# A change to a kernel

A Trainium2 kernel in Tile for eight cores. Each change is traced through the code before it is run; then its result is given, and at the end why.

## The inputs

From the reference program:

~~~python
kernel_name = 'mk_prb_d1_jaxref_r4_a04eaa'
~~~

The reference program's inputs, by name, type and shape, before any split over the cores:

~~~text
L0_attn_hidden_states: bfloat16 [4, 1024, 256]
L0_attn_Wq: bfloat16 [256, 256]
L0_attn_bq: bfloat16 [256]
L0_attn_Wk: bfloat16 [256, 256]
L0_attn_bk: bfloat16 [256]
L0_attn_Wv: bfloat16 [256, 256]
L0_attn_bv: bfloat16 [256]
L0_attn_Wo: bfloat16 [256, 256]
L0_attn_bo: bfloat16 [256]
L0_attn_emb_rel_k: bfloat16 [1, 9, 16]
L0_attn_emb_rel_v: bfloat16 [1, 9, 16]
L0_ffn_gate_w: bfloat16 [256, 8]
L0_ffn_gate_b: bfloat16 [8]
L0_ffn_w1: bfloat16 [8, 256, 1024]
L0_ffn_w3: bfloat16 [8, 256, 1024]
L0_ffn_w2: bfloat16 [8, 1024, 256]
~~~

## The kernel

This version passes the check below. Parts that the changes do not touch are left out, as marked.

~~~python
import ml_dtypes
import numpy as np
import concourse.bass as bass
import concourse.dve_ops as dve_ops
from concourse import mybir
from concourse.bass import IndirectOffsetOnAxis
from concourse.libnrt import PhysicalAddress, logical_to_physical_core_id
from concourse.replica_groups import get_dma_mask_from_physical
BF = mybir.dt.bfloat16
F32 = mybir.dt.float32
I32 = mybir.dt.int32
U32 = mybir.dt.uint32
ALU = mybir.AluOpType
AF = mybir.ActivationFunctionType
AX = mybir.AxisListType
PSUM = bass.MemoryType.PSUM
DRAM = bass.MemoryType.DRAM
ENG = mybir.EngineType
def input_shard_spec():
    return {"L0_attn_hidden_states": (("core_a", "core_b"), None, None)}
def chip_route(node, src, dst):
    ps = logical_to_physical_core_id(src, node)
    pd = logical_to_physical_core_id(dst, node)
    return get_dma_mask_from_physical(ps, pd), PhysicalAddress.from_phys(pd)
def constants():
# ... lines 26 to 31 left out
    selc = np.zeros((128, 4, 4, 16))
# ... lines 33 to 46 left out
    cf = np.concatenate([mq, np.tile(512.0 * np.arange(8), (128, 1)), hm.reshape(128, 8), np.tile(hm64, (1, 1)), np.tile(np.arange(512.0), (128, 1))], 1)
    r, c, m = np.arange(16), np.arange(16), np.arange(9)
    c9 = ((c[None, None] - r[None, :, None] + 4) % 16 == m[:, None, None]).astype(float)
    cv = np.tile(c9[:, :, None, :], (1, 1, 4, 1)).reshape(9, 1024)
# ... lines 51 to 53 left out
def kernel(tc, ins, outs):
    nc = tc.nc
    V, S, G, T, SP = nc.vector, nc.scalar, nc.gpsimd, nc.tensor, nc.sync
# ... lines 57 to 65 left out
    with ExitStack() as ctx:
        def pool(name, bufs=1, **k):
            return ctx.enter_context(tc.tile_pool(name=name, bufs=bufs, **k))
        cst = pool("cst")
        dram = pool("dram", space=DRAM)
        wk = pool("wk", bufs=2)
        pp = pool("pp", bufs=5)
        wA = pool("wA", bufs=4)
        psS = pool("psS", bufs=3, space=PSUM)
        psO = pool("psO", bufs=1, space=PSUM)
        psM = pool("psM", bufs=1, space=PSUM)
        sched = ExitStack()
        sched.enter_context(tc.manual_schedule())
        def ct(shape, dt=BF, name=None):
            return cst.tile(shape, dt, name=name)
        def mbank(shape, dt=F32, name="mb"):
            return psM.tile(shape, dt, name=name, tag="m")
        def sbank(shape, dt=F32, name="sb"):
            return psS.tile(shape, dt, name=name, tag="s")
        cb = ct([128, 948], name="cb")
        S.dma_start(out=cb[:, 0:128], in_=cb_d[:, 0:128])
        ident, bmask = cb[:, 0:128], cb[:, 128:264]
        upp, ones = cb[:, 264:392], cb[:, 392:520]
        selc = cb[:, 520:776].rearrange("p (g m) -> p g m", g=4)
# ... lines 90 to 92 left out
        wq, wk_, wv = (ct([128, 2, 256], name=n) for n in ("wq", "wk_", "wv"))
        def load_w(eng, t, nm):
            eng.dma_start(out=t[:], in_=a[nm][:, :].rearrange("(k p) f -> p k f", p=128))
# ... lines 96 to 102 left out
        cf = ct([128, 534], F32, name="cf")
        bqk = ct([128, 4], name="bqk")
        S.dma_start(out=bqk[:, 0:2], in_=a["bq"][:].rearrange("(g p) -> p g", p=128), allow_slow_non_contiguous=True)
        S.dma_start(out=cf[:, 0:22], in_=cf_d[:, 0:22])
        ek9 = ct([9, 8, 16], name="ek9")
        ekp = a["emb_rel_k"][0, :, :]
        S.dma_start(out=ek9[:], in_=bass.AP(ekp.tensor, ekp.offset, [[16, 9], [0, 8], [1, 16]]))
        c9 = ct([9, 1280], name="c9")
        S.dma_start(out=c9[:, 0:256], in_=c9_d[:, 0:256])
        load_w(S, wk_, "Wk")
        S.dma_start(out=bqk[:, 2:4], in_=a["bk"][:].rearrange("(g p) -> p g", p=128), allow_slow_non_contiguous=True)
# ... lines 114 to 125 left out
        def load_w13(e, z):
            t = wA.tile([128, 2, 1024], BF, name=("w1t", "w3t")[z])
            SP.dma_start(out=t[:], in_=a[("w1", "w3")[z]][e].rearrange("(k p) f -> p k f", p=128))
            wt[e] = wt.get(e, ()) + (t,)
        def load_w2(e):
            w2t = wA.tile([128, 8, 256], BF, name="w2t")
            SP.dma_start(out=w2t[:], in_=a["w2"][e].rearrange("(k p) f -> p k f", p=128))
            wt[e] = wt[e] + (w2t,)
# ... lines 134 to 136 left out
        rs_d = dram.tile([4, 16, 4, 512], BF, name="rs_d")
# ... lines 138 to 145 left out
        y_sb = ct([128, 2, 4, 256], name="y_sb")
# ... lines 147 to 157 left out
        hi = ct([128, 8, 256], name="hi")
        xT = ct([128, 2, 1024], name="xT")
        def stats(ks):
            for k in ks:
                V.bn_stats(out=st[:, k, :], in_=x_sb[:, k, :])
            for k in ks:
                V.bn_aggr(out=mv[:, k, :], in_=st[:, k, :])
        def rstds(k0, k1):
            S.activation(out=lnv[:, k0:k1], in_=mv[:, k0:k1, 1], func=AF.Ln, bias=epst[:])
            S.activation(out=rstd[:, k0:k1], in_=lnv[:, k0:k1], func=AF.Exp, scale=-0.5)
        def normalise(ks, eng):
            for k in ks:
                eng.tensor_scalar(out=hi[:, k, :], in0=x_sb[:, k, :], scalar1=mv[:, k, 0:1], scalar2=rstd[:, k:k + 1], op0=ALU.subtract, op1=ALU.mult)
        def transposes(ks, src, dst, bank):
            n = len(ks)
            ps = bank([128, 2, n * 128], BF, name="trp")
            for i, k in enumerate(ks):
                for d in range(2):
                    T.transpose(out=ps[:, d, i * 128:(i + 1) * 128], in_=src[:, k, d * 128:(d + 1) * 128], identity=ident)
            k0 = ks[0]
            return ps, (dst[:, :, k0 * 128:(k0 + n) * 128])
        qm = ct([128, 2, 2, 512], name="qm")
        kT = ct([128, 2, 1024], name="kT")
        bqkf = ct([128, 4], F32, name="bqkf")
        bqm = ct([128, 1], F32, name="bqm")
        def proj_q(gg, bank, act=False):
            ps = bank([128, 512], name="qps")
            for k in range(2):
                T.matmul(out=ps[:], lhsT=wq[:, k, gg * 128:(gg + 1) * 128], rhs=xT[:, k, 0:512], start=k == 0, stop=k == 1)
            for z in range(2):
                if z and act:
                    S.activation(out=qm[:, gg, z, :], in_=ps[:], func=AF.Identity, bias=bqm[:], scale=cf[:, 1:2])
                else:
                    V.tensor_scalar(out=qm[:, gg, z, :], in0=ps[:], scalar1=bqkf[:, gg:gg + 1], scalar2=cf[:, z:z + 1], op0=ALU.add, op1=ALU.mult)
        def proj_k(gg, c, bank, act):
            ps = bank([128, 512], name="kps")
            for k in range(2):
                T.matmul(out=ps[:], lhsT=wk_[:, k, gg * 128:(gg + 1) * 128], rhs=xT[:, k, c * 512:(c + 1) * 512], start=k == 0, stop=k == 1)
            dst = kT[:, gg, c * 512:(c + 1) * 512]
            if act:
                S.activation(out=dst, in_=ps[:], func=AF.Identity, bias=bqkf[:, 2 + gg:3 + gg])
            else:
                V.tensor_scalar(out=dst, in0=ps[:], scalar1=bqkf[:, 2 + gg:3 + gg], scalar2=None, op0=ALU.add)
        def proj_v(ts, bank=mbank):
            ps = bank([128, len(ts), 256], name="vps")
            for i, t in enumerate(ts):
                for k in range(2):
                    T.matmul(out=ps[:, i, :], lhsT=xT[:, k, t * 128:(t + 1) * 128], rhs=wv[:, k, :], start=(i == 0 and k == 0), stop=k == 1, skip_group_check=True)
            for i, t in enumerate(ts):
                V.tensor_tensor(out=vs[:, t, :, 0:16], in0=ps[:, i, :].rearrange("p (h d) -> p h d", d=16), in1=bvb[:].rearrange("p (h d) -> p h d", d=16), op=ALU.add)
        e2 = ct([128, 256], name="e2")
        ek = ct([128, 2, 16, 4, 16], name="ek")
        def build_ek():
            ps = mbank([128, 256], name="ekps")
            T.matmul(out=ps[:], lhsT=ek9[:].rearrange("m h d -> m (h d)"), rhs=c9[:, 0:256], start=True, stop=True)
            V.tensor_copy(out=e2[:], in_=ps[:])
        def mask_ek(z):
            for g in range(4):
                V.tensor_scalar(out=ek[:, z, :, g, :], in0=e2[:].rearrange("p (r c) -> p r c", c=16), scalar1=cf[:, 10 + 4 * z + g:11 + 4 * z + g], scalar2=None, op0=ALU.mult)
        at_t = {}
        def rel_k(hg, bank=mbank):
            gg, z = hg // 2, hg % 2
            ps = bank([64, 512], name="rsps")
            for r in range(16):
                T.matmul(out=ps[:, r::16], lhsT=ek[:, z, r].rearrange("p g c -> p (g c)"), rhs=qm[:, gg, z, r::16], start=r == 0, stop=True, skip_group_check=True)
            rs = wk.tile([64, 512], BF, name="rs_sb")
            V.tensor_copy(out=rs[:], in_=ps[:])
            SP.dma_start(out=rs_d[hg].rearrange("c g i -> g c i"), in_=rs[:])
            s = rs_d[hg]
            SP.dma_start(out=rsr[hg % 2][:, 4:2052], in_=bass.AP(s.tensor, s.offset, [[0, 8], [2048, 16], [1, 2048]]))
        def rel_mask(hg):
            R = rsr[hg % 2]
            at = wk.tile([128, 4, 4, 136], BF, name="at")
            ate = wk.tile([128, 4, 8], BF, name="ate")
            r4 = R[:, 4:2052].rearrange("p (g i) -> p g i", g=4)
            for z, sl in ((0, r4[:, :, 0:4]), (1, r4[:, :, 508:512])):
                V.tensor_tensor(out=ate[:, :, 4 * z:4 * z + 4], in0=sl, in1=emask[:, 4 * z:4 * z + 4].unsqueeze(1).to_broadcast([128, 4, 4]), op=ALU.mult)
            s = R[:, 0:136]
            V.tensor_tensor(out=at[:], in0=bass.AP(s.tensor, s.offset, [list(s.ap[0]), [512, 4], [128, 4], [1, 136]]),
                            in1=bmask.unsqueeze(1).unsqueeze(1).to_broadcast([128, 4, 4, 136]), op=ALU.mult)
            at_t[hg] = (at, ate)
# ... lines 239 to 244 left out
        V.tensor_copy(out=bqkf[:], in_=bqk[:])
        V.tensor_tensor(out=bqm[:], in0=bqkf[:, 0:1], in1=cf[:, 1:2], op=ALU.mult)
        build_ek()
        ps, dst = transposes([0, 1, 2, 3], hi, xT, sbank)
        S.activation(out=dst[:, 0], in_=ps[:, 0], func=AF.Copy)
        V.tensor_copy(out=dst[:, 1], in_=ps[:, 1])
        normalise([5, 6], G)
        normalise([7, 4], V)
        mask_ek(0)
        proj_q(0, sbank, True)
        ps, dst = transposes([4, 5, 6, 7], hi, xT, sbank)
        rel_k(0)
        S.activation(out=dst[:, 0], in_=ps[:, 0], func=AF.Copy)
        V.tensor_copy(out=dst[:, 1], in_=ps[:, 1])
        proj_k(0, 1, sbank, True)
        proj_k(0, 0, sbank, True)
        SP.dma_start(out=c9[:, 256:1280], in_=c9_d[:, 256:1280])
        ev9 = ct([9, 16], name="ev9")
        SP.dma_start(out=ev9[:], in_=a["emb_rel_v"][0, :, :])
# ... lines 264 to 271 left out
        wo = ct([128, 2, 256], name="wo")
# ... lines 273 to 277 left out
        y_d = dram.tile([4096, 256], BF, name="y_d")
        ev2 = ct([64, 256], name="ev2")
        evt = ct([64, 16, 4, 16], name="evt")
        def build_ev():
            ps = mbank([64, 256], name="evps")
            for r in range(16):
# ... lines 284 to 288 left out
        xr = ct([128, 4, 256], F32, name="xr")
        x32 = xr
        lo = ct([128, 4, 256], name="lo")
        lT = ct([128, 2, 512], name="lT")
        lg = ct([128, 4, 8], F32, name="lg")
        cw = ct([128, 4, 2], F32, name="cw")
        pm = ct([128, 4, 8], F32, name="pm")
        ixu = ct([128, 2, 4], U32, name="ixu")
# ... lines 297 to 299 left out
        posb = ct([128, 5, 8], F32, name="posb")
        def gate_lo():
            for k in range(4):
                G.tensor_scalar(out=x32[:, k, :], in0=x_sb[:, k, :], scalar1=mv[:, k, 0:1], scalar2=rstd[:, k:k + 1], op0=ALU.subtract, op1=ALU.mult)
            for k in range(4):
                G.tensor_tensor(out=lo[:, k, :], in0=x32[:, k, :], in1=hi[:, k, :], op=ALU.subtract)
        def gate_tr():
            ps, dst = transposes([0, 1, 2, 3], lo, lT, mbank)
            V.tensor_copy(out=dst, in_=ps[:])
        def gate_logits():
            lgp = mbank([128, 4, 8], name="lgp")
            for tt in range(4):
                n = 0
                for src in (xT, lT):
                    for k in range(2):
                        T.matmul(out=lgp[:, tt, :], lhsT=src[:, k, tt * 128:(tt + 1) * 128], rhs=gw[:, k, :], start=(tt == 0 and n == 0), stop=n == 3, skip_group_check=True)
                        n += 1
            V.tensor_tensor(out=lg[:], in0=lgp[:], in1=gbb[:].unsqueeze(1).to_broadcast([128, 4, 8]), op=ALU.add)
            mx = ct([128, 4, 8], F32, name="mx")
            mi = ct([128, 4, 8], U32, name="mi")
            for tt in range(4):
                V.max(out=mx[:, tt, :], in_=lg[:, tt, :])
            for tt in range(4):
                V.max_index(out=mi[:, tt, :], in_max=mx[:, tt, :], in_values=lg[:, tt, :])
            mif = ct([128, 4, 2], F32, name="mif")
            V.tensor_copy(out=mif[:], in_=mi[:, :, 0:2])
            for z in range(2):
                V.tensor_tensor(out=oh[:, z], in0=iot[:, 0:8].unsqueeze(1).to_broadcast([128, 4, 8]), in1=mif[:, :, z:z + 1].to_broadcast([128, 4, 8]), op=ALU.is_equal)
            V.tensor_tensor(out=msk[:], in0=oh[:, 0], in1=oh[:, 1], op=ALU.add)
            V.tensor_copy(out=mskb[:], in_=msk[:])
            dl = ct([128, 4], F32, name="dl")
            V.tensor_tensor(out=dl[:], in0=mx[:, :, 1], in1=mx[:, :, 0], op=ALU.subtract)
            ed = ct([128, 4], F32, name="ed")
            S.activation(out=ed[:], in_=dl[:], func=AF.Exp)
            e1 = ct([128, 4], F32, name="e1")
            def late():
                V.tensor_scalar(out=e1[:], in0=ed[:], scalar1=1.0, scalar2=None, op0=ALU.add)
                V.reciprocal(out=cw[:, :, 0], in_=e1[:])
                V.tensor_tensor(out=cw[:, :, 1], in0=cw[:, :, 0], in1=ed[:], op=ALU.mult)
            return late
        cni = ct([1, 3, 8], I32, name="cni")
        def gate_pos():
            pos = mbank([128, 5, 8], name="pos")
            for tt in range(5):
# ... lines 344 to 354 left out
            V.tensor_scalar(out=pm[:], in0=pm[:], scalar1=-1.0, scalar2=None, op0=ALU.add)
        def gate_index():
            ixf = ct([128, 2, 4], F32, name="ixf")
            tmp8 = ct([128, 2, 4, 8], F32, name="tmp8")
# ... lines 359 to 364 left out
        sr = {}
        def load_counts(nm, z):
            e, et = {"pe": (T, ENG.PE), "act": (S, ENG.Activation), "dve": (V, ENG.DVE)}[nm]
            _, vals = nc.values_load_multi_w_load_instructions(cni[0:1, z, :], engines=[et], min_val=1, max_val=512, skip_runtime_bounds_check_because="n is clamped to [1, 512] on DVE")
            for i0 in (0, 4):
                regs = [e.shape_register(z * 8 + i0 + i) for i in range(4)]
                e.move_shape(regs, [[(1, vals[i0 + i])] for i in range(4)])
                for i in range(4):
                    sr[nm, z, i0 + i] = regs[i]
        xgt = {}
        def gather(e):
            dv = sr["dve", 0, e]
            sel = wk.tile([128, 4, 512], BF, name="sel")
            for tt in range(4):
                V.tensor_scalar(out=sel[:, tt, :].shape_from_register(dv), in0=iot.shape_from_register(dv), scalar1=pm[:, tt, e:e + 1], scalar2=None, op0=ALU.is_equal)
            xg = wA.tile([128, 2, 512], BF, name="xg")
            xgt[e] = xg
            def mm():
                dp = sr["pe", 0, e]
                for k in range(2):
                    ps = mbank([128, 512], name="gps")
                    for tt in range(4):
                        T.matmul(out=ps[:].shape_from_register(dp), lhsT=hi[:, tt, k * 128:(k + 1) * 128], rhs=sel[:, tt, :].shape_from_register(dp), start=tt == 0, stop=tt == 3)
                    V.tensor_copy(out=xg[:, k, :].shape_from_register(dv), in_=ps[:].shape_from_register(dv))
            return mm
        class FFN:
            def __init__(self, e, f2):
                self.e, self.f2 = e, f2
            def fill(self):
                dp = sr["pe", 0, self.e]
                w1t, w3t = wt[self.e][:2]
                self.p2 = []
                for ft in (2 * self.f2, 2 * self.f2 + 1):
                    p2 = sbank([128, 2, 512], name="hps")
                    for z, w in enumerate((w1t, w3t)):
                        for k in range(2):
                            T.matmul(out=p2[:, z, :].shape_from_register(dp), lhsT=w[:, k, ft * 128:(ft + 1) * 128], rhs=xgt[self.e][:, k, :].shape_from_register(dp), start=k == 0, stop=k == 1)
                    self.p2.append(p2)
            def act(self):
                da, dv = sr["act", 0, self.e], sr["dve", 0, self.e]
                for i, p2 in enumerate(self.p2):
                    sl = wk.tile([128, 512], BF, name="sl")
                    S.activation(out=sl[:].shape_from_register(da), in_=p2[:, 0, :].shape_from_register(da), func=AF.Silu)
                    V.custom_op(dve_ops.TENSOR_MUL_SAT, out=hT[self.e % 4][:, 2 * self.f2 + i, :].shape_from_register(dv), in0=p2[:, 1, :].shape_from_register(dv),
                                in1=sl[:].shape_from_register(dv), s0=3.38e38, s1=-3.38e38)
            def post(self):
                pass
        def y_half(e, hf):
            h, w2t = hT[e % 4], wt[e][2]
            ps = mbank([128, 2, 256], name="yps")
            for i in range(2):
                s_ = 2 * hf + i
                z = (0, 1, 2, 2)[s_]
                for ft in range(8):
                    o_, r_ = ps[:, i, :], w2t[:, ft, :]
                    if z:
                        o_, r_ = o_.shape_from_register(sr["pe", z, e]), r_.shape_from_register(sr["pe", z, e])
                    T.matmul(out=o_, lhsT=h[:, ft, s_ * 128:(s_ + 1) * 128], rhs=r_, start=i == 0 and ft == 0, stop=ft == 7, skip_group_check=True)
                o_, i_ = y_sb[:, e % 2, s_, :], ps[:, i, :]
                if z:
                    o_, i_ = o_.shape_from_register(sr["dve", z, e]), i_.shape_from_register(sr["dve", z, e])
                V.tensor_copy(out=o_, in_=i_)
            if hf:
                if e < 4:
                    load_w2(e + 4)
                SP.dma_start(out=y_d[e * 512:(e + 1) * 512, :].rearrange("(s p) d -> p s d", p=128), in_=y_sb[:, e % 2])
        On = ct([128, 4, 256], name="On")
        rec = ct([128, 4, 4, 4], F32, name="rec")
        aT = ct([128, 2, 512], name="aT")
        O_t, pb_t, us_t = {}, {}, {}
        def win(t):
            w0, w1 = max(0, 128 * t - 4), min(512, 128 * t + 132)
            return w0, w1, w0 - (128 * t - 4)
        class Attn:
            def __init__(self, hg, t, first, last):
                self.hg, self.t, self.first, self.last = hg, t, first, last
                self.mid, self.end = [], []
            def fill(self):
                hg, t = self.hg, self.t
                gg, z = hg // 2, hg % 2
                self.S = [sbank([128, 2, 512], name="s_ps") for _ in range(2)]
                if t <= 4:
                    at, ate = at_t[hg]
                    for g in range(4):
                        bank = self.S[g // 2][:, g % 2, :]
                        if t < 4:
                            w0, w1, o = win(t)
                            T.matmul(out=bank[:, w0:w1], lhsT=ident, rhs=at[:, g, t, o:o + w1 - w0], start=True, stop=False, skip_group_check=True)
                        else:
                            T.matmul(out=bank[:, 0:4], lhsT=ident, rhs=ate[:, g, 0:4], start=True, stop=False, skip_group_check=True)
                            T.matmul(out=bank[:, 508:512], lhsT=ident, rhs=ate[:, g, 4:8], start=False, stop=False, skip_group_check=True)
                for g in range(4):
                    T.matmul(out=self.S[g // 2][:, g % 2, :], lhsT=kT[32 * g:32 * g + 32, gg, t * 128:(t + 1) * 128], rhs=qm[32 * g:32 * g + 32, gg, z, :],
                             start=t > 4, stop=True, tile_position=(32 * g, 0), skip_group_check=True)
            def act(self):
                hg, t = self.hg, self.t
                self.P = []
                if t <= 4 and hg not in pb_t:
                    pb_t[hg] = (wk.tile([128, 4, 4, 10, 16], BF, name="pb"), wk.tile([128, 4, 8], BF, name="pbe"))
                for u in range(2):
                    P = pp.tile([128, 2, 512], BF, name="P")
                    Pn = P[:].rearrange("p s (r m) -> p s m r", m=32)
                    S.activation(out=Pn, in_=self.S[u][:].rearrange("p s (m r) -> p s m r", r=16), func=AF.Exp)
                    self.P.append(P)
                    gs = slice(2 * u, 2 * u + 2)
                    E = V if u or hg == 3 else G
                    if t < 4:
                        m0, m1 = max(0, 8 * t - 1), min(32, 8 * t + 9)
                        o = m0 - (8 * t - 1)
                        n = m1 - m0
                        E.tensor_tensor(out=pb_t[hg][0][:, gs, t, o:o + n, :], in0=Pn[:, :, m0:m1, :], in1=bwide[:, o:o + n, :].unsqueeze(1).to_broadcast([128, 2, n, 16]), op=ALU.mult)
                    elif t == 4:
                        for z in range(2):
                            E.tensor_tensor(out=pb_t[hg][1][:, gs, 4 * z:4 * z + 4], in0=Pn[:, :, 31 * z, 12 * z:12 * z + 4],
                                            in1=emask[:, 4 * z:4 * z + 4].unsqueeze(1).to_broadcast([128, 2, 4]), op=ALU.mult)
            def post(self):
                hg, t = self.hg, self.t
                gg, z = hg // 2, hg % 2
                if self.first:
                    O_t[hg] = psO.tile([128, 4, 4, 17], F32, name="O", tag="o")
                O = O_t[hg]
                for u in range(2):
                    for s in range(2):
                        g = 2 * u + s
                        for tt in range(4):
                            T.matmul(out=O[:, tt, g, :], lhsT=self.P[u][:, s, tt * 128:(tt + 1) * 128], rhs=vs[:, t, 8 * gg + 2 * g + z, :],
                                     start=(self.first and g == 0 and tt == 0), stop=self.last, skip_group_check=True)
                    if u == 0:
                        for f in self.mid:
                            f()
                for f in self.end:
                    f()
                if self.last:
                    finish(hg)
        def u_mm(hg):
            ups = mbank([64, 512], name="ups")
            pb, pbe = pb_t[hg]
            n = 0
            for g in range(4):
                for t in range(4):
                    w0, w1, o = win(t)
                    T.matmul(out=ups[:, w0:w1], lhsT=selc[:, g, :], rhs=pb[:, g, t].rearrange("p m r -> p (m r)")[:, 12 + o:12 + o + w1 - w0], start=n == 0, stop=True, skip_group_check=True)
                    n += 1
                for z in range(2):
                    T.matmul(out=ups[:, 508 * z:508 * z + 4], lhsT=selc[:, g, :], rhs=pbe[:, g, 4 * z:4 * z + 4], start=False, stop=True, skip_group_check=True)
            us = wk.tile([64, 512], BF, name="us")
            V.tensor_copy(out=us[:], in_=ups[:])
            us_t[hg] = us
        def relv_mm(hg):
            O, us = O_t[hg], us_t[hg]
            for r in range(16):
                rr = r % 4
                T.matmul(out=O[32 * rr:32 * rr + 32, r // 4, :, 0:16], lhsT=us[:, r::16], rhs=evt[:, r].rearrange("p g d -> p (g d)"),
                         start=False, stop=True, tile_position=(0, 32 * rr), skip_group_check=True)
        def finish(hg):
            O = O_t[hg]
            V.reciprocal(out=rec[:, :, hg, :], in_=O[:, :, :, 16])
            V.tensor_tensor(out=On[:, :, hg * 64:hg * 64 + 64].rearrange("p t (h d) -> p t h d", d=16), in0=O[:, :, :, 0:16],
                            in1=rec[:, :, hg, :].unsqueeze(3).to_broadcast([128, 4, 4, 16]), op=ALU.mult)
        def o_transpose(gg, bank=mbank):
            ps = bank([128, 512], BF, name="ot")
            for tt in range(4):
                T.transpose(out=ps[:, tt * 128:(tt + 1) * 128], in_=On[:, tt, gg * 128:(gg + 1) * 128], identity=ident)
            V.tensor_copy(out=aT[:, gg, :].rearrange("p (m r) -> p r m", r=16), in_=ps[:].rearrange("p (r m) -> p r m", m=32))
        def wo_first():
            for k2 in range(2):
                ps = mbank([128, 2, 256], name="wops")
                for i in range(2):
                    k = 2 * k2 + i
                    T.matmul(out=ps[:, i, :], lhsT=aT[:, 0, k * 128:(k + 1) * 128], rhs=wo[:, 0, :], start=i == 0, stop=True, skip_group_check=True)
                V.tensor_tensor(out=xr[:, 2 * k2:2 * k2 + 2, :], in0=ps[:], in1=xr[:, 2 * k2:2 * k2 + 2, :], op=ALU.add)
        def xr_init():
            for k in range(4):
                G.tensor_tensor(out=xr[:, k, :], in0=x_sb[:, k, :], in1=bob[:], op=ALU.add)
        yg = ct([128, 2, 4, 256], name="yg")
        def combine_gather():
            for tt in range(4):
                for z in range(2):
                    G.indirect_dma_start(out=yg[:, z, tt, :], out_offset=None, in_=y_d[:, :], in_offset=IndirectOffsetOnAxis(ap=ixu[:, z, tt:tt + 1], axis=0))
        def combine_add():
            for tt in range(4):
                for z in range(2):
                    V.scalar_tensor_tensor(out=xr[:, tt, :], in0=yg[:, z, tt, :], scalar=cw[:, tt, z:z + 1], in1=xr[:, tt, :], op0=ALU.mult, op1=ALU.add)
        orders = [[5, 6, 4, 0, 1, 2, 3, 7]] + [list(range(8))] * 3
        steps = []
        for hg in range(4):
            for i, t in enumerate(orders[hg]):
                steps.append(Attn(hg, t, i == 0, i == 7))
        box = {}
        def put(n, *fs):
            steps[n].end.extend(fs)
        proj_v([5, 6])
        put(0, lambda: proj_v([4, 0]), gate_lo, lambda: rel_mask(0))
        put(1, lambda: proj_v([1, 2]), lambda: mask_ek(1))
        put(2, lambda: proj_v([3, 7]), lambda: rel_k(1))
        put(3, gate_tr)
        put(4, lambda: box.update(late=gate_logits()))
        put(5, gate_pos, lambda: box["late"](), build_ev)
        put(6, lambda: rel_mask(1), lambda: load_counts("dve", 0), lambda: proj_q(1, mbank))
        steps[7].mid.append(lambda: u_mm(0))
        put(7, lambda: relv_mm(0), lambda: box.update(g0=gather(0)))
        put(8, lambda: load_counts("pe", 0), lambda: box["g0"](), lambda: box.update(g1=gather(1)), xr_init)
        put(9, lambda: box["g1"](), lambda: box.update(g2=gather(2)), lambda: proj_k(1, 0, mbank, False))
        put(10, lambda: box["g2"](), lambda: box.update(g3=gather(3)), lambda: load_counts("act", 0))
        put(11, lambda: box["g3"](), lambda: rel_k(2), lambda: proj_k(1, 1, mbank, False))
        for hg in (1, 2, 3):
            put(8 * hg + 5, lambda hg=hg: u_mm(hg))
            put(8 * hg + 6, lambda hg=hg: relv_mm(hg))
        put(12, lambda: load_counts("pe", 1), lambda: load_counts("dve", 1), lambda: box.update(g=gather(4)), lambda: y_half(0, 0))
        put(13, lambda: box["g"](), lambda: load_counts("pe", 2), lambda: load_counts("dve", 2), lambda: y_half(0, 1), lambda: box.update(g=gather(5)))
        put(14, lambda: rel_mask(2), lambda: box["g"](), lambda: y_half(1, 0), lambda: box.update(g=gather(6)))
        put(15, lambda: box["g"](), lambda: y_half(1, 1), lambda: box.update(g=gather(7)))
        put(16, lambda: box["g"](), lambda: y_half(2, 0), lambda: o_transpose(0), gate_index)
        put(17, lambda: y_half(2, 1), lambda: rel_k(3), lambda: y_half(3, 0))
        put(18, wo_first, lambda: y_half(3, 1))
        for j, n in enumerate((19, 19, 20, 20, 21, 22, 23, 23)):
            put(n, lambda j=j: y_half(4 + j // 2, j % 2))
        put(20, lambda: rel_mask(3))
        put(24, combine_gather)
        put(30, combine_add)
        items = []
        for n, st_ in enumerate(steps):
            items.append(st_)
            if n in (11, 17):
                c = 0 if n == 11 else 4
                items += [FFN(e, f) for e in range(c, c + 4) for f in range(4)]
        items[0].fill()
        for i, it in enumerate(items):
            it.act()
            if i + 1 < len(items):
                items[i + 1].fill()
            it.post()
            if isinstance(it, FFN) and it.e < 4 and it.f2 == 3:
                load_w13(it.e + 4, 0)
                load_w13(it.e + 4, 1)
        mine = ct([128, 4, 256], name="mine")
        every = hall[:, 0:2].rearrange("p e f n -> p (e f n)").rearrange("p (r k d) -> p r k d", r=8, k=4)
        o_transpose(1)
        wp = sbank([128, 4, 256], name="wp")
        for k in range(4):
            T.matmul(out=wp[:, k, :], lhsT=aT[:, 1, k * 128:(k + 1) * 128], rhs=wo[:, 1, :], start=k % 2 == 0, stop=True, skip_group_check=True)
        for k2 in range(2):
            V.tensor_tensor(out=mine[:, 2 * k2:2 * k2 + 2, :], in0=wp[:, 2 * k2:2 * k2 + 2, :], in1=xr[:, 2 * k2:2 * k2 + 2, :], op=ALU.add)
        sched.close()
        of = out[:, :, :].rearrange("b l d -> (b l) d").rearrange("(r k p) d -> r p k d", r=8, p=128)
        with tc.collective(replica_groups=[list(range(8))], shared_outs=[every], sems=2) as cc:
            for arm in tc.SwitchCoreId(engines=[ENG.Pool, ENG.SP], n=256):
# ... lines 612 to 614 left out
                if rank == 0:
                    SP.dma_start(out=of[0], in_=mine[:])
                    cc.wait_entry_barrier(synchronizes=[every])
                    for k2 in range(2):
                        ks = slice(2 * k2, 2 * k2 + 2)
                        n = sum(chip_route(node, base + r, base)[0].bit_count() for r in range(1, 8))
                        cc.wait_inc(cc.sems[k2], n, acquire=[every[:, :, ks]])
                        for k in (2 * k2, 2 * k2 + 1):
                            SP.dma_start(out=of[1:8, :, k, :].rearrange("r p d -> p r d"), in_=every[:, 1:8, k])
# ... lines 624 to 629 left out
~~~

## The check

Each version is built for the chip and then run in the instruction-level simulator with its race detector on. The run must end, and the outputs must be finite and agree with the reference within bounds. A version can fail by a data race, a semaphore race, a deadlock, NaN or inf, wrong values, a read of memory that it has not written, or a refusal by the build. The simulator fills memory that was never written with NaN and refuses most reads of bytes that still belong to an earlier tile. Tile gives a tile its slot at its first write; tiles of one tag take their slots in the order in which the code first writes them, while other ready work may be reordered; a deadlock over slots is found when the kernel is built.

## Change 1, to the kernel above

~~~diff
--- before.py
+++ after.py
@@ -69,7 +69,7 @@
         cst = pool("cst")
         dram = pool("dram", space=DRAM)
         wk = pool("wk", bufs=2)
-        pp = pool("pp", bufs=5)
+        pp = pool("pp", bufs=6)
         wA = pool("wA", bufs=4)
         psS = pool("psS", bufs=3, space=PSUM)
         psO = pool("psO", bufs=1, space=PSUM)
@@ -78,8 +78,19 @@
         sched.enter_context(tc.manual_schedule())
         def ct(shape, dt=BF, name=None):
             return cst.tile(shape, dt, name=name)
+        mis = psM.tile([128, 512], F32, name="mis")
+        turn = [0]
         def mbank(shape, dt=F32, name="mb"):
-            return psM.tile(shape, dt, name=name, tag="m")
+            n = int(np.prod(shape[1:]))
+            turn[0] ^= 1
+            v = mis[0:shape[0], 256 * turn[0]:256 * turn[0] + 256]
+            if dt == BF:
+                v = v.bitcast(BF)
+            assert n <= v.shape[1], shape
+            v = v[:, 0:n]
+            if len(shape) == 3:
+                v = v.rearrange("p (a b) -> p a b", b=shape[2])
+            return v
         def sbank(shape, dt=F32, name="sb"):
             return psS.tile(shape, dt, name=name, tag="s")
         cb = ct([128, 948], name="cb")
@@ -180,24 +191,25 @@
         kT = ct([128, 2, 1024], name="kT")
         bqkf = ct([128, 4], F32, name="bqkf")
         bqm = ct([128, 1], F32, name="bqm")
-        def proj_q(gg, bank, act=False):
-            ps = bank([128, 512], name="qps")
+        def proj_q(gg, bank, act=False, c0=0, n=512):
+            ps = bank([128, n], name="qps")
+            cs = slice(c0, c0 + n)
             for k in range(2):
-                T.matmul(out=ps[:], lhsT=wq[:, k, gg * 128:(gg + 1) * 128], rhs=xT[:, k, 0:512], start=k == 0, stop=k == 1)
+                T.matmul(out=ps[:], lhsT=wq[:, k, gg * 128:(gg + 1) * 128], rhs=xT[:, k, cs], start=k == 0, stop=k == 1)
             for z in range(2):
                 if z and act:
-                    S.activation(out=qm[:, gg, z, :], in_=ps[:], func=AF.Identity, bias=bqm[:], scale=cf[:, 1:2])
+                    S.activation(out=qm[:, gg, z, cs], in_=ps[:], func=AF.Identity, bias=bqm[:], scale=cf[:, 1:2])
                 else:
-                    V.tensor_scalar(out=qm[:, gg, z, :], in0=ps[:], scalar1=bqkf[:, gg:gg + 1], scalar2=cf[:, z:z + 1], op0=ALU.add, op1=ALU.mult)
-        def proj_k(gg, c, bank, act):
-            ps = bank([128, 512], name="kps")
+                    V.tensor_scalar(out=qm[:, gg, z, cs], in0=ps[:], scalar1=bqkf[:, gg:gg + 1], scalar2=cf[:, z:z + 1], op0=ALU.add, op1=ALU.mult)
+        def proj_k(gg, bank, act, c0, n=512):
+            ps = bank([128, n], name="kps")
+            cs = slice(c0, c0 + n)
             for k in range(2):
-                T.matmul(out=ps[:], lhsT=wk_[:, k, gg * 128:(gg + 1) * 128], rhs=xT[:, k, c * 512:(c + 1) * 512], start=k == 0, stop=k == 1)
-            dst = kT[:, gg, c * 512:(c + 1) * 512]
+                T.matmul(out=ps[:], lhsT=wk_[:, k, gg * 128:(gg + 1) * 128], rhs=xT[:, k, cs], start=k == 0, stop=k == 1)
             if act:
-                S.activation(out=dst, in_=ps[:], func=AF.Identity, bias=bqkf[:, 2 + gg:3 + gg])
+                S.activation(out=kT[:, gg, cs], in_=ps[:], func=AF.Identity, bias=bqkf[:, 2 + gg:3 + gg])
             else:
-                V.tensor_scalar(out=dst, in0=ps[:], scalar1=bqkf[:, 2 + gg:3 + gg], scalar2=None, op0=ALU.add)
+                V.tensor_scalar(out=kT[:, gg, cs], in0=ps[:], scalar1=bqkf[:, 2 + gg:3 + gg], scalar2=None, op0=ALU.add)
         def proj_v(ts, bank=mbank):
             ps = bank([128, len(ts), 256], name="vps")
             for i, t in enumerate(ts):
@@ -217,11 +229,13 @@
         at_t = {}
         def rel_k(hg, bank=mbank):
             gg, z = hg // 2, hg % 2
-            ps = bank([64, 512], name="rsps")
-            for r in range(16):
-                T.matmul(out=ps[:, r::16], lhsT=ek[:, z, r].rearrange("p g c -> p (g c)"), rhs=qm[:, gg, z, r::16], start=r == 0, stop=True, skip_group_check=True)
             rs = wk.tile([64, 512], BF, name="rs_sb")
-            V.tensor_copy(out=rs[:], in_=ps[:])
+            n = 512 if bank is sbank else 256
+            for c0 in range(0, 512, n):
+                ps = bank([64, n], name="rsps")
+                for r in range(16):
+                    T.matmul(out=ps[:, r::16], lhsT=ek[:, z, r].rearrange("p g c -> p (g c)"), rhs=qm[:, gg, z, c0 + r:c0 + n:16], start=r == 0, stop=True, skip_group_check=True)
+                V.tensor_copy(out=rs[:, c0:c0 + n], in_=ps[:])
             SP.dma_start(out=rs_d[hg].rearrange("c g i -> g c i"), in_=rs[:])
             s = rs_d[hg]
             SP.dma_start(out=rsr[hg % 2][:, 4:2052], in_=bass.AP(s.tensor, s.offset, [[0, 8], [2048, 16], [1, 2048]]))
@@ -253,11 +267,11 @@
         mask_ek(0)
         proj_q(0, sbank, True)
         ps, dst = transposes([4, 5, 6, 7], hi, xT, sbank)
-        rel_k(0)
+        rel_k(0, sbank)
         S.activation(out=dst[:, 0], in_=ps[:, 0], func=AF.Copy)
         V.tensor_copy(out=dst[:, 1], in_=ps[:, 1])
-        proj_k(0, 1, sbank, True)
-        proj_k(0, 0, sbank, True)
+        proj_k(0, sbank, True, 512)
+        proj_k(0, sbank, True, 0)
         SP.dma_start(out=c9[:, 256:1280], in_=c9_d[:, 256:1280])
         ev9 = ct([9, 16], name="ev9")
         SP.dma_start(out=ev9[:], in_=a["emb_rel_v"][0, :, :])
@@ -304,8 +318,9 @@
             for k in range(4):
                 G.tensor_tensor(out=lo[:, k, :], in0=x32[:, k, :], in1=hi[:, k, :], op=ALU.subtract)
         def gate_tr():
-            ps, dst = transposes([0, 1, 2, 3], lo, lT, mbank)
-            V.tensor_copy(out=dst, in_=ps[:])
+            for h_ in range(2):
+                ps, dst = transposes([2 * h_, 2 * h_ + 1], lo, lT, mbank)
+                V.tensor_copy(out=dst, in_=ps[:])
         def gate_logits():
             lgp = mbank([128, 4, 8], name="lgp")
             for tt in range(4):
@@ -330,9 +345,9 @@
             dl = ct([128, 4], F32, name="dl")
             V.tensor_tensor(out=dl[:], in0=mx[:, :, 1], in1=mx[:, :, 0], op=ALU.subtract)
             ed = ct([128, 4], F32, name="ed")
-            S.activation(out=ed[:], in_=dl[:], func=AF.Exp)
             e1 = ct([128, 4], F32, name="e1")
             def late():
+                S.activation(out=ed[:], in_=dl[:], func=AF.Exp)
                 V.tensor_scalar(out=e1[:], in0=ed[:], scalar1=1.0, scalar2=None, op0=ALU.add)
                 V.reciprocal(out=cw[:, :, 0], in_=e1[:])
                 V.tensor_tensor(out=cw[:, :, 1], in0=cw[:, :, 0], in1=ed[:], op=ALU.mult)
@@ -371,7 +386,7 @@
                 e.move_shape(regs, [[(1, vals[i0 + i])] for i in range(4)])
                 for i in range(4):
                     sr[nm, z, i0 + i] = regs[i]
-        xgt = {}
+        xgt, selt = {}, {}
         def gather(e):
             dv = sr["dve", 0, e]
             sel = wk.tile([128, 4, 512], BF, name="sel")
@@ -379,14 +394,26 @@
                 V.tensor_scalar(out=sel[:, tt, :].shape_from_register(dv), in0=iot.shape_from_register(dv), scalar1=pm[:, tt, e:e + 1], scalar2=None, op0=ALU.is_equal)
             xg = wA.tile([128, 2, 512], BF, name="xg")
             xgt[e] = xg
-            def mm():
-                dp = sr["pe", 0, e]
+            selt[e] = sel
+        class Gather:
+            def __init__(self, e):
+                self.e = e
+            def fill(self):
+                e = self.e
+                dp, dv = sr["pe", 0, e], sr["dve", 0, e]
+                ps = sbank([128, 2, 512], name="gps")
                 for k in range(2):
-                    ps = mbank([128, 512], name="gps")
                     for tt in range(4):
-                        T.matmul(out=ps[:].shape_from_register(dp), lhsT=hi[:, tt, k * 128:(k + 1) * 128], rhs=sel[:, tt, :].shape_from_register(dp), start=tt == 0, stop=tt == 3)
-                    V.tensor_copy(out=xg[:, k, :].shape_from_register(dv), in_=ps[:].shape_from_register(dv))
-            return mm
+                        T.matmul(out=ps[:, k, :].shape_from_register(dp), lhsT=hi[:, tt, k * 128:(k + 1) * 128], rhs=selt[e][:, tt, :].shape_from_register(dp), start=tt == 0, stop=tt == 3)
+                for k in range(2):
+                    V.tensor_copy(out=xgt[e][:, k, :].shape_from_register(dv), in_=ps[:, k, :].shape_from_register(dv))
+                if e % 4 < 2:
+                    gather(e + 2)
+            def act(self):
+                pass
+            def post(self, mid):
+                for f in mid:
+                    f()
         class FFN:
             def __init__(self, e, f2):
                 self.e, self.f2 = e, f2
@@ -407,24 +434,23 @@
                     S.activation(out=sl[:].shape_from_register(da), in_=p2[:, 0, :].shape_from_register(da), func=AF.Silu)
                     V.custom_op(dve_ops.TENSOR_MUL_SAT, out=hT[self.e % 4][:, 2 * self.f2 + i, :].shape_from_register(dv), in0=p2[:, 1, :].shape_from_register(dv),
                                 in1=sl[:].shape_from_register(dv), s0=3.38e38, s1=-3.38e38)
-            def post(self):
-                pass
-        def y_half(e, hf):
+            def post(self, mid):
+                for f in mid:
+                    f()
+        def y_tile(e, s_):
             h, w2t = hT[e % 4], wt[e][2]
-            ps = mbank([128, 2, 256], name="yps")
-            for i in range(2):
-                s_ = 2 * hf + i
-                z = (0, 1, 2, 2)[s_]
-                for ft in range(8):
-                    o_, r_ = ps[:, i, :], w2t[:, ft, :]
-                    if z:
-                        o_, r_ = o_.shape_from_register(sr["pe", z, e]), r_.shape_from_register(sr["pe", z, e])
-                    T.matmul(out=o_, lhsT=h[:, ft, s_ * 128:(s_ + 1) * 128], rhs=r_, start=i == 0 and ft == 0, stop=ft == 7, skip_group_check=True)
-                o_, i_ = y_sb[:, e % 2, s_, :], ps[:, i, :]
+            z = (0, 1, 2, 2)[s_]
+            ps = mbank([128, 256], name="yps")
+            for ft in range(8):
+                o_, r_ = ps[:], w2t[:, ft, :]
                 if z:
-                    o_, i_ = o_.shape_from_register(sr["dve", z, e]), i_.shape_from_register(sr["dve", z, e])
-                V.tensor_copy(out=o_, in_=i_)
-            if hf:
+                    o_, r_ = o_.shape_from_register(sr["pe", z, e]), r_.shape_from_register(sr["pe", z, e])
+                T.matmul(out=o_, lhsT=h[:, ft, s_ * 128:(s_ + 1) * 128], rhs=r_, start=ft == 0, stop=ft == 7, skip_group_check=True)
+            o_, i_ = y_sb[:, e % 2, s_, :], ps[:]
+            if z:
+                o_, i_ = o_.shape_from_register(sr["dve", z, e]), i_.shape_from_register(sr["dve", z, e])
+            V.tensor_copy(out=o_, in_=i_)
+            if s_ == 3:
                 if e < 4:
                     load_w2(e + 4)
                 SP.dma_start(out=y_d[e * 512:(e + 1) * 512, :].rearrange("(s p) d -> p s d", p=128), in_=y_sb[:, e % 2])
@@ -438,7 +464,7 @@
         class Attn:
             def __init__(self, hg, t, first, last):
                 self.hg, self.t, self.first, self.last = hg, t, first, last
-                self.mid, self.end = [], []
+                self.pre, self.mid, self.end = [], [], []
             def fill(self):
                 hg, t = self.hg, self.t
                 gg, z = hg // 2, hg % 2
@@ -477,7 +503,7 @@
                         for z in range(2):
                             E.tensor_tensor(out=pb_t[hg][1][:, gs, 4 * z:4 * z + 4], in0=Pn[:, :, 31 * z, 12 * z:12 * z + 4],
                                             in1=emask[:, 4 * z:4 * z + 4].unsqueeze(1).to_broadcast([128, 2, 4]), op=ALU.mult)
-            def post(self):
+            def post(self, mid):
                 hg, t = self.hg, self.t
                 gg, z = hg // 2, hg % 2
                 if self.first:
@@ -490,25 +516,28 @@
                             T.matmul(out=O[:, tt, g, :], lhsT=self.P[u][:, s, tt * 128:(tt + 1) * 128], rhs=vs[:, t, 8 * gg + 2 * g + z, :],
                                      start=(self.first and g == 0 and tt == 0), stop=self.last, skip_group_check=True)
                     if u == 0:
-                        for f in self.mid:
+                        for f in mid:
                             f()
-                for f in self.end:
-                    f()
                 if self.last:
+                    relv_mm(hg)
                     finish(hg)
         def u_mm(hg):
-            ups = mbank([64, 512], name="ups")
             pb, pbe = pb_t[hg]
-            n = 0
-            for g in range(4):
-                for t in range(4):
-                    w0, w1, o = win(t)
-                    T.matmul(out=ups[:, w0:w1], lhsT=selc[:, g, :], rhs=pb[:, g, t].rearrange("p m r -> p (m r)")[:, 12 + o:12 + o + w1 - w0], start=n == 0, stop=True, skip_group_check=True)
-                    n += 1
-                for z in range(2):
-                    T.matmul(out=ups[:, 508 * z:508 * z + 4], lhsT=selc[:, g, :], rhs=pbe[:, g, 4 * z:4 * z + 4], start=False, stop=True, skip_group_check=True)
             us = wk.tile([64, 512], BF, name="us")
-            V.tensor_copy(out=us[:], in_=ups[:])
+            for hf in range(2):
+                ups = mbank([64, 256], name="ups")
+                n = 0
+                for g in range(4):
+                    for t in range(4):
+                        w0, w1, o = win(t)
+                        c0, c1 = max(w0, 256 * hf), min(w1, 256 * hf + 256)
+                        if c0 >= c1:
+                            continue
+                        T.matmul(out=ups[:, c0 - 256 * hf:c1 - 256 * hf], lhsT=selc[:, g, :], rhs=pb[:, g, t].rearrange("p m r -> p (m r)")[:, 12 + o + c0 - w0:12 + o + c1 - w0],
+                                 start=n == 0, stop=True, skip_group_check=True)
+                        n += 1
+                    T.matmul(out=ups[:, 252 * hf:252 * hf + 4], lhsT=selc[:, g, :], rhs=pbe[:, g, 4 * hf:4 * hf + 4], start=False, stop=True, skip_group_check=True)
+                V.tensor_copy(out=us[:, 256 * hf:256 * hf + 256], in_=ups[:])
             us_t[hg] = us
         def relv_mm(hg):
             O, us = O_t[hg], us_t[hg]
@@ -526,77 +555,110 @@
             for tt in range(4):
                 T.transpose(out=ps[:, tt * 128:(tt + 1) * 128], in_=On[:, tt, gg * 128:(gg + 1) * 128], identity=ident)
             V.tensor_copy(out=aT[:, gg, :].rearrange("p (m r) -> p r m", r=16), in_=ps[:].rearrange("p (r m) -> p r m", m=32))
-        def wo_first():
-            for k2 in range(2):
-                ps = mbank([128, 2, 256], name="wops")
-                for i in range(2):
-                    k = 2 * k2 + i
-                    T.matmul(out=ps[:, i, :], lhsT=aT[:, 0, k * 128:(k + 1) * 128], rhs=wo[:, 0, :], start=i == 0, stop=True, skip_group_check=True)
-                V.tensor_tensor(out=xr[:, 2 * k2:2 * k2 + 2, :], in0=ps[:], in1=xr[:, 2 * k2:2 * k2 + 2, :], op=ALU.add)
+        def wo_first(k):
+            ps = mbank([128, 256], name="wops")
+            T.matmul(out=ps[:], lhsT=aT[:, 0, k * 128:(k + 1) * 128], rhs=wo[:, 0, :], start=True, stop=True, skip_group_check=True)
+            V.tensor_tensor(out=xr[:, k, :], in0=ps[:], in1=xr[:, k, :], op=ALU.add)
         def xr_init():
             for k in range(4):
                 G.tensor_tensor(out=xr[:, k, :], in0=x_sb[:, k, :], in1=bob[:], op=ALU.add)
-        yg = ct([128, 2, 4, 256], name="yg")
+        yg = [lo, lT[:].rearrange("p k (a d) -> p (k a) d", d=256)]
         def combine_gather():
             for tt in range(4):
                 for z in range(2):
-                    G.indirect_dma_start(out=yg[:, z, tt, :], out_offset=None, in_=y_d[:, :], in_offset=IndirectOffsetOnAxis(ap=ixu[:, z, tt:tt + 1], axis=0))
+                    G.indirect_dma_start(out=yg[z][:, tt, :], out_offset=None, in_=y_d[:, :], in_offset=IndirectOffsetOnAxis(ap=ixu[:, z, tt:tt + 1], axis=0))
         def combine_add():
             for tt in range(4):
                 for z in range(2):
-                    V.scalar_tensor_tensor(out=xr[:, tt, :], in0=yg[:, z, tt, :], scalar=cw[:, tt, z:z + 1], in1=xr[:, tt, :], op0=ALU.mult, op1=ALU.add)
-        orders = [[5, 6, 4, 0, 1, 2, 3, 7]] + [list(range(8))] * 3
+                    V.scalar_tensor_tensor(out=xr[:, tt, :], in0=yg[z][:, tt, :], scalar=cw[:, tt, z:z + 1], in1=xr[:, tt, :], op0=ALU.mult, op1=ALU.add)
+        orders = [[5, 6, 7, 0, 1, 2, 3, 4]] + [list(range(8))] * 3
         steps = []
         for hg in range(4):
             for i, t in enumerate(orders[hg]):
                 steps.append(Attn(hg, t, i == 0, i == 7))
         box = {}
-        def put(n, *fs):
-            steps[n].end.extend(fs)
-        proj_v([5, 6])
-        put(0, lambda: proj_v([4, 0]), gate_lo, lambda: rel_mask(0))
-        put(1, lambda: proj_v([1, 2]), lambda: mask_ek(1))
-        put(2, lambda: proj_v([3, 7]), lambda: rel_k(1))
-        put(3, gate_tr)
-        put(4, lambda: box.update(late=gate_logits()))
-        put(5, gate_pos, lambda: box["late"](), build_ev)
-        put(6, lambda: rel_mask(1), lambda: load_counts("dve", 0), lambda: proj_q(1, mbank))
-        steps[7].mid.append(lambda: u_mm(0))
-        put(7, lambda: relv_mm(0), lambda: box.update(g0=gather(0)))
-        put(8, lambda: load_counts("pe", 0), lambda: box["g0"](), lambda: box.update(g1=gather(1)), xr_init)
-        put(9, lambda: box["g1"](), lambda: box.update(g2=gather(2)), lambda: proj_k(1, 0, mbank, False))
-        put(10, lambda: box["g2"](), lambda: box.update(g3=gather(3)), lambda: load_counts("act", 0))
-        put(11, lambda: box["g3"](), lambda: rel_k(2), lambda: proj_k(1, 1, mbank, False))
+        fl = {}
+        def put(n, where, f, *args):
+            fl.setdefault((n, where), []).append(lambda: f(*args))
+        gate_lo()
+        proj_v([5])
+        proj_v([6])
+        for n, where, t in ((0, "mid", 7), (0, "end", 0), (1, "mid", 1), (1, "end", 2), (2, "mid", 3), (2, "end", 4)):
+            put(n, where, proj_v, [t])
+        put(0, "end", mask_ek, 1)
+        put(1, "end", rel_mask, 0)
+        put(2, "end", rel_k, 1)
+        put(3, "mid", gate_tr)
+        put(4, "mid", lambda: box.update(late=gate_logits()))
+        put(5, "mid", build_ev)
+        put(5, "end", gate_pos)
+        put(6, "pre", proj_q, 1, mbank, False, 0, 256)
+        put(6, "mid", proj_q, 1, mbank, False, 256, 256)
+        put(6, "end", rel_mask, 1)
+        put(6, "end", lambda: box["late"]())
+        put(6, "end", load_counts, "dve", 0)
+        put(7, "mid", proj_k, 1, mbank, False, 0, 256)
+        put(7, "end", proj_k, 1, mbank, False, 256, 256)
+        put(8, "pre", u_mm, 0)
+        put(8, "end", load_counts, "pe", 0)
+        put(9, "pre", proj_k, 1, mbank, False, 512, 256)
+        put(9, "mid", proj_k, 1, mbank, False, 768, 256)
+        put(9, "end", xr_init)
+        for e in range(2):
+            put(10 + e, "end", gather, e)
+            put(18 + e, "end", gather, 4 + e)
+        put(10, "mid", rel_k, 2)
+        put(10, "end", load_counts, "act", 0)
+        put(11, "mid", load_counts, "pe", 1)
+        put(11, "end", load_counts, "dve", 1)
         for hg in (1, 2, 3):
-            put(8 * hg + 5, lambda hg=hg: u_mm(hg))
-            put(8 * hg + 6, lambda hg=hg: relv_mm(hg))
-        put(12, lambda: load_counts("pe", 1), lambda: load_counts("dve", 1), lambda: box.update(g=gather(4)), lambda: y_half(0, 0))
-        put(13, lambda: box["g"](), lambda: load_counts("pe", 2), lambda: load_counts("dve", 2), lambda: y_half(0, 1), lambda: box.update(g=gather(5)))
-        put(14, lambda: rel_mask(2), lambda: box["g"](), lambda: y_half(1, 0), lambda: box.update(g=gather(6)))
-        put(15, lambda: box["g"](), lambda: y_half(1, 1), lambda: box.update(g=gather(7)))
-        put(16, lambda: box["g"](), lambda: y_half(2, 0), lambda: o_transpose(0), gate_index)
-        put(17, lambda: y_half(2, 1), lambda: rel_k(3), lambda: y_half(3, 0))
-        put(18, wo_first, lambda: y_half(3, 1))
-        for j, n in enumerate((19, 19, 20, 20, 21, 22, 23, 23)):
-            put(n, lambda j=j: y_half(4 + j // 2, j % 2))
-        put(20, lambda: rel_mask(3))
-        put(24, combine_gather)
-        put(30, combine_add)
+            put(8 * hg + 6, "pre", u_mm, hg)
+        put(12, "pre", load_counts, "pe", 2)
+        put(12, "pre", load_counts, "dve", 2)
+        put(14, "end", rel_mask, 2)
+        put(17, "pre", o_transpose, 0)
+        for k in range(4):
+            put(18 + k // 2, ("pre", "end")[k % 2], wo_first, k)
+        put(16, "pre", rel_k, 3)
+        put(20, "end", rel_mask, 3)
+        for j in range(32):
+            e, s_ = j // 4, j % 4
+            n, w = (12 + j // 2, ("mid", "end")[j % 2]) if e < 4 else (20 + (j - 16) // 3, ("pre", "mid", "end")[(j - 16) % 3])
+            put(n, w, y_tile, e, s_)
+        put(19, "end", gate_index)
+        put(25, "end", combine_gather)
+        put(31, "end", combine_add)
         items = []
         for n, st_ in enumerate(steps):
-            items.append(st_)
-            if n in (11, 17):
+            items.append((n, st_))
+            if n in (11, 19):
                 c = 0 if n == 11 else 4
-                items += [FFN(e, f) for e in range(c, c + 4) for f in range(4)]
-        items[0].fill()
-        for i, it in enumerate(items):
+                items += [(None, Gather(e)) for e in (c, c + 1)]
+                for e in range(c, c + 4):
+                    items += [(None, FFN(e, f)) for f in range(4)]
+                    if e < c + 2:
+                        items.append((None, Gather(e + 2)))
+        items[0][1].fill()
+        prev = None
+        for i, (n, it) in enumerate(items):
             it.act()
             if i + 1 < len(items):
-                items[i + 1].fill()
-            it.post()
+                items[i + 1][1].fill()
+            for f in fl.get((n, "pre"), ()):
+                f()
+            mid = fl.get((n, "mid"), ())
+            if prev is not None:
+                prev.post(mid)
+            else:
+                for f in mid:
+                    f()
+            for f in fl.get((n, "end"), ()):
+                f()
+            prev = it
             if isinstance(it, FFN) and it.e < 4 and it.f2 == 3:
                 load_w13(it.e + 4, 0)
                 load_w13(it.e + 4, 1)
+        prev.post(())
         mine = ct([128, 4, 256], name="mine")
         every = hall[:, 0:2].rearrange("p e f n -> p (e f n)").rearrange("p (r k d) -> p r k d", r=8, k=4)
         o_transpose(1)
~~~

### Trace

1. The hunks in order.
 - `pp` goes from 5 to 6 bufs.
 - The `psM` tag "m" gives way to one tile `mis` [128,512] F32, handed out in 256-column halves.
 - `proj_q`, `proj_k`, `rel_k`, `gate_tr`, `u_mm`, `wo_first` and `y_tile` are cut to fit a half.
 - `ed`'s Exp moves into `late`.
 - `gather` splits into a sel part and a class `Gather` using `sbank`.
 - `post` takes `mid` and runs one item late; `relv_mm` moves into the last `post`.
 - `yg` aliases `lo` and `lT`.
 - The first head group's order and the whole placement table change.

2. Space. PSUM: `psS` is 3 x 4 KiB = 6 banks, `psO` 1, and `mis` is 128 x 2 KiB, 1 bank, so 8 of 8 as before. SBUF: +2 KiB for one more P, -4 KiB for `yg`. This closes.

3. Does every `mbank` request fit? F32 requests: `ekps` 256, `vps` [128,1,256], `rsps` 256, `lgp` 32, `pos` 40, `evps` 256, `ups` 256, `yps` 256, `wops` 256. BF requests: the `gate_tr` bank is [128,2,256] = 512 and `ot` is 512, against 256 F32 bitcast to 512 BF. `proj_q` and `proj_k` on `mbank` pass n=256. `assert n <= v.shape[1]` holds for all. `rel_k(0, sbank)` keeps 512 in an `sbank` slot.

4. Can a start in one half damage the other half? The Trainium skill's PSUM page says `first_mm` clears bits over the whole 2 KiB bank on the written quadrants, leaving data alone. Damage therefore needs a group still open in the other half. Each `mbank` user issues all its matmuls in one run: `proj_v` k=0,1; `y_tile` ft 0..7; `u_mm` one half wholly before the next `mbank`; `gate_logits` 16 in a row. The mid callbacks split only the O accumulation, which sits in the `psO` bank. The order on PE is program order, so finished data stays intact and no open sum is lost.
 `build_ev` and `gate_pos` are partly left out; nothing is concluded from their hidden lines.

5. Can PE write half 1 while VectorE reads half 0? That would be a bank collision. Both views belong to one tile, `mis`, and Tile serializes any same-bank pair of two engines within a tensor. Reuse of a half is an overlap of the same bytes and is ordered too. It costs time, not correctness.

6. `u_mm` by hand.
 - hf=0: t=0 gives 0..132, t=1 124..256, t=2 252..256, t=3 (380..512) is skipped.
 - hf=1: t=0 (0..132) is skipped; t=1 gives 256..260, local 0..4, and carries start with n==0; t=2 gives 256..388; t=3 380..512.
 - Source for t=1, hf=1: 12+0+(256-124)=144, which is column 112+144=256 of the P window. Correct.
 - `pbe`: hf=0 goes to 0..4, hf=1 to local 252..256, global 508..512.
 All 256 columns get a first write with the bit clear, then adds. Closed.

7. `rel_k` halves: `qm[..., c0+r:c0+256:16]` has 16 columns against `ps[:, r::16]` with 16. Both halves of `rs` are copied before the DMA. Closed.

8. Placement, hg 0 order 5,6,7,0,1,2,3,4. `at_t[0]` is set at 1 end; t=0 is item 3, filled in iteration 2. `vs`: item i posts in iteration i+1; t=7 is needed at iteration 3 and written at 0 mid, where `prev is None` still runs mid; t=4 is needed at 8 and written at 2 end. `rel_mask(1)` at 6 end precedes the fill of item 8 in iteration 7; `rel_mask(2)` at 14 end precedes 15; `rel_mask(3)` at 20 end precedes 23. `kT[:,1]` is complete at 9 mid, `qm[:,1]` at 6 mid, with first use in `rel_k(2)` at 10 and Attn 16's fill in 15.

9. `us_t[0]`: item 7 (t=4) writes `pbe` in its act; `u_mm(0)` is at 8 pre, before `prev.post` of item 7 calls `relv_mm(0)`. For hg=3, `u_mm` is at 30 pre and the post runs after the loop, before `o_transpose(1)`. `O` of hg 1 is first written in iteration 9, after `finish(0)` in 8. `o_transpose(0)` at 17 pre follows `finish(1)` in 16. `evt` comes from 5 mid, before 8.

10. P slots: when item i+1 acts, item i holds 2 and i+1 takes 2, so 4 of 6 are live. `psS`: act consumes both S tiles before the next fill. Both close without a wait on later code.

11. The sel slots deserve a trace, with `wk` bufs=2. `gather(0)` is at 10 end. In iteration 11 `items[12][1].fill()` runs Gather(0), which ends with `gather(2)`; only after that does 11 end run `gather(1)`. The write order is 0,2,1,3. sel0 takes slot A, sel2 slot B. sel1 takes A after Gather(0)'s matmuls, already issued. Gather(1).fill in iteration 12 reads sel1, then writes sel3.
 Question: does sel3 wait on sel2? sel2 is read only by Gather(2), behind FFN(0). A strict rotation would hand sel3 slot B, and VectorE would stall ahead of the FFN(0) multiplies that PE needs: a deadlock. Tile allocates from a free pool, though, and A is released by Gather(1)'s matmuls, issued just before. sel3 gets A, B stays with sel2, and Gather(2) and Gather(3) read their own data. The second round, 4,6,5,7, is the same. It closes on the free pool, and is the most delicate point.

12. `xg`: its slot comes at the `tensor_copy` in `Gather.fill`, order 0,1,2,3, with 4 bufs. Gather(4) reuses xg0 after FFN(0..3). Registers: dve 0 at 6 end, pe 0 at 8 end, act 0 at 10 end, pe 1 at 11 mid, dve 1 at 11 end, pe 2 and dve 2 at 12 pre; the first `y_tile` is at 12 mid and uses z=2 at 13.

13. `y_tile`: j=0..15 covers 12 mid to 19 end, before FFN(4) overwrites `hT[0]`. j=16 is at 20 pre, after all FFN acts; j=31 gives 20+5=25 pre; `combine_gather` is at 25 end. `load_w2(e+4)` runs at s_==3, first in step 13, and `wt[4]` already has two entries from `load_w13`. The old w2 tile's last matmul is already issued.

14. `yg` alias: `lo` is last read by `gate_tr` (3 mid) and `lT` by `gate_logits` (4 mid); the indirect DMA writes come at 25. `lT` viewed as "p (k a) d" is contiguous [128,4,256]. `xr_init` at 9 overwrites `x32` after `gate_lo`. `late` at 6 end computes `ed` before reading it; `cw` is used at 31. `gate_index` is left out; it runs at 19, before its `ixu` is used.

15. Engine legality: `Gather` copies PSUM on VectorE, GpSimd touches only SBUF, and transposes write BF views of even unit-step runs, which the Trainium skill's PSUM page gives as landing at their own addresses.

16. Weighing: no certain fault was found. The riskiest new accesses are the shared bank `mis`, closed by contiguous groups and same-tensor bank ordering, and the sel order 0,2,1,3, closed by the freed slot A. The forecast is a pass, with a slot deadlock as the main remaining doubt.

Verdict before the run: it passes the check (chance of passing: 70 in 100).

### Result

The version passed the check.

## Why change 1 passed

A near version deadlocked:

~~~text
concourse.bass_interp.DeadlockException: Deadlock detected!
Tile w2t_2032 (needed by I-2033, InstDMACopy from kernel.py::143) is waiting for a slot of tag 'w2t' (without tag= or offset=, a tile's tag is its name) of pool 'wA' (bufs=4); all of that tag's slots are held by w2t_1595, w2t_1730, w2t_1908, w2t_301.
Tile sel_1954 (needed by I-1955, InstTensorScalarPtr from kernel.py::394) is waiting for a slot of tag 'sel' (without tag= or offset=, a tile's tag is its name) of pool 'wk' (bufs=2); all of that tag's slots are held by sel_1831, sel_1893.
If the tiles on a line above must be live at the same time, raise bufs= for their tag or give some of them another tag.
[cut]
~~~

From that version to this one:

~~~diff
--- before.py
+++ after.py
@@ -408,4 +408,6 @@
                 for k in range(2):
                     V.tensor_copy(out=xgt[e][:, k, :].shape_from_register(dv), in_=ps[:, k, :].shape_from_register(dv))
+                if e % 4 < 2:
+                    gather(e + 2)
             def act(self):
                 pass
@@ -603,7 +605,7 @@
         put(9, "mid", proj_k, 1, mbank, False, 768, 256)
         put(9, "end", xr_init)
-        for e in range(4):
-            put(8 + e, "end", gather, e)
-            put(16 + e, "end", gather, 4 + e)
+        for e in range(2):
+            put(10 + e, "end", gather, e)
+            put(18 + e, "end", gather, 4 + e)
         put(10, "mid", rel_k, 2)
         put(10, "end", load_counts, "act", 0)
~~~

The place that could most easily have broken is the two-slot tag `sel`: four experts' selectors share it in each round.

In the near version, a loop put all four `gather` calls of a round at step ends, the second round at 16 to 19. By the tile numbers, `sel_1831` and `sel_1893` are likely experts 4 and 5, and the waiting `sel_1954` expert 6, written at the end of step 18. `Gather(4).fill()` runs only in iteration 19, so expert 6's write came before the reads that free expert 4's slot.

In between on TensorE stand `wo_first` and `y_tile` matmuls into `mis`. The VectorE instructions that read their results queue behind the blocked write, so TensorE likely never reaches `Gather(4)`. That edge is not printed in the message. The `w2t_2032` wait is likely a consequence: `load_w2(7)` follows expert 3's tiles.

Here `if e % 4 < 2: gather(e + 2)` stands after the matmuls that read `selt[e]`, and only two selectors per round go to step ends. Write order is 4, 6, 5, 7. Experts 4 and 6 find both slots free of the first round. Expert 5 needs expert 4's slot and expert 7 needs expert 5's; both readers are issued earlier.

The rule, from the message and the stated slot rule, is that a tile gets its slot at its first write, and waits while all are held.

On a chip. No chip run of this version is shown, and a pass in the simulator leaves that open.

The trace in hindsight. The forecast was right. Step 11 decided it: it derived the write order 0, 2, 1, 3 and found each reused slot's reader already issued. 

Step 11 rested on Tile allocating from a free pool and not by strict rotation; the build without a deadlock settles that doubt for this schedule. It dismissed the second round as "the same", though there, unlike in the first, matmuls into `mis` stand between step 18's end and `Gather(4)`, the likely closing edge of the near version's cycle. Step 5 treated that ordering as time only.

Steps 4, 9 and 14 passed over partly printed `build_ev`, `gate_pos` and `gate_index`; the simulated run settles those for this build.

To carry over. When a change moves the writes of tiles sharing a two-slot tag, list their first writes in code order and check that each reuse comes after the issue of the last read of the tile it displaces, with no engine stalled between.
